# A change to a kernel

A Trainium2 kernel in Tile for eight cores. Each change is traced through the code before it is run; then its result is given, and at the end why.

## The inputs

From the reference program:

~~~python
kernel_name = 'mk_audio_tower_d1_tok_audfeat768_r4_d629cf'
~~~

The reference program's inputs, by name, type and shape, before any split over the cores:

~~~text
x: bfloat16 [64, 375, 192]
L0_tok_w: bfloat16 [192, 192]
L0_attn_w_qkv: bfloat16 [576, 192]
L0_attn_b_qkv: bfloat16 [576]
L0_attn_w_proj: bfloat16 [192, 192]
L0_attn_b_proj: bfloat16 [192]
L0_attn_sw_qkv: bfloat16 [576]
L0_attn_sw_proj: bfloat16 [192]
L0_attn_s_a1: bfloat16 [1]
L0_attn_s_attn: bfloat16 [1]
L0_attn_s_a2: bfloat16 [1]
L0_attn_s_a3: bfloat16 [1]
L0_ffn_scale: bfloat16 [192]
L0_ffn_gate_w: bfloat16 [16, 192]
L0_ffn_gate_b: bfloat16 [16]
L0_ffn_w1: bfloat16 [16, 192, 384]
L0_ffn_b1: bfloat16 [16, 384]
L0_ffn_w2: bfloat16 [16, 192, 192]
L0_ffn_b2: bfloat16 [16, 192]
~~~

## The kernel

This version passes the check below. Parts that the changes do not touch are left out, as marked.

~~~python
import math
import numpy as np
import concourse.bass as bass
from concourse import mybir
DT = mybir.dt
A = mybir.AluOpType
AF = mybir.ActivationFunctionType
AX = mybir.AxisListType
NB = 8
N = 187
C = 192
E = 16
H = 12
W = 192
NPAIR = 4
# ... lines 16 to 28 stand in the diff
    const = np.zeros((128, 132), np.float32)
    const[:, :128] = np.eye(128, dtype=np.float32)
    p = np.arange(128)
    const[:, 128] = (p // 16) % 2 == 0
    const[:, 129] = (p // 16) % 2 == 1
    const[16:18, 130] = 1.0
    const_t = nc.inline_tensor(const)
# ... lines 36 to 44 stand in the diff
        bigp = pool("big", 2)
        ffp = pool("ffp", 3)
        dramp = pool("dram", 2, bass.MemoryType.DRAM)
        ps_mn = pool("ps_mn", 3, PS)
        ps_ff = pool("ps_ff", 3, PS)
        ps_sm = pool("ps_sm", 2, PS)
        def psum(pl, name):
            return pl.tile([128, 512], f32, name=name)
        def many(nm, shape, dt, n=2):
            return [cp.tile(shape, dt, name=f"{nm}{i}") for i in range(n)]
        xin = many("xin", [128, 3, 2, C], bf)
        for t in xin:
            V.memset(t[:, 2, :, :], 0.0)
        def load_x(pr):
# ... lines 59 to 96 stand in the diff
        V.tensor_copy(idb[:], id32)
        V.tensor_copy(idh[:], id32)
        idh256 = cp.tile([128, 128], f16, name="idh256")
        V.tensor_scalar(idh256[:], id32, 256.0, None, A.mult)
        K = cp.tile([128, 96], f32, name="K")
        nk = [0]
        def sv():
            nk[0] += 1
            return K[:, nk[0] - 1:nk[0]]
        def ts(in0, s1, s2=None, op0=A.mult, op1=None, o=None):
            o = sv() if o is None else o
            if op1 is None:
# ... lines 109 to 135 left out
        V.tensor_copy(s4, sc16[:])
# ... lines 137 to 148 left out
        off = ts(tt(Bf, x0, A.mult), -0.5, op0=A.add)
# ... lines 150 to 154 left out
        G.tensor_tensor(sig, q1, hb[:], A.pow)
        nsx = tt(ts(sig, -1.0), x0, A.mult)
        tb = tt(ts(x0, 2.0, -0.5, A.mult, A.add), ts(b_i, 0.5), A.subtract)
        sqb = tt(sig, tb, A.mult)
        kk = tt(tt(b_i, b_i, A.mult), rc, A.mult)
        kk = ts(kk, -64.0, 256.0, A.mult, A.add)
        s3d = ts(s3, 2.0)
        osc = tt(tt(s1, r2_, A.mult), ts(c_i, 0.5, 0.5, A.mult, A.min), A.mult)
        assert nk[0] <= 96
        w1a = cp.tile([128, 8, 6, 128], bf, name="w1a")
        w1b = cp.tile([128, 8, 6, 128], bf, name="w1b")
        w2c = cp.tile([128, 8, 3, C], bf, name="w2c")
        b2t = cp.tile([16, C], bf, name="b2t")
        def load_w():
            G.memset(w1b[64:128], 0.0)
            w1v = ins["L0_ffn_w1"].rearrange("(q t) k (h r) -> t h k q r", t=2, h=2)
            b1v = ins["L0_ffn_b1"].rearrange("(q t) (h r) -> t h q r", t=2, h=2)
# ... lines 172 to 185 stand in the diff
        xT1b = many("xT1b", [66, 384], f16)
        for t in xT1b:
            G.memset(t[64:66, :], 1.0)
        tT1b = many("tT1b", [128, 384], f16)
        for t in tT1b:
            G.memset(t[64:128, :], 0.0)
            G.memset(t[64:65, :], 1.0)
        vmain = many("vmain", [128, 2, H, 32], bf)
        vtail = many("vtail", [128, 2, 2, H, 32], bf)
        for t in vmain + vtail:
            G.memset(t[:], 0.0)
# ... lines 197 to 211 left out
        def transpose_in(dst, lo, hi, src, r):
            for t in range(2):
                T.transpose(dst[0:r, t * W:t * W + 128], src[:, t, lo:hi], idh[:])
            T.transpose(bmaj(dst[0:r, :])[:, :, 128:192], src[:, 2, lo:hi], idh[:])
        sas = {}
        def stage_a(pr):
            pp = pr % 2
            X = V if pr == 0 else G
            xt = xin[pp]
            db = w1p.tile([128, 3, C], f16, name="db")
            V.tensor_tensor(db[:], xt[:, :, 0, :], xt[:, :, 1, :], A.subtract)
            df = w1p.tile([128, 3, C], f32, name="df")
            xs = w1p.tile([128, 3, C], f32, name="xs")
            X.tensor_tensor(df[:], xt[:, :, 0, :], xt[:, :, 1, :], A.subtract)
            yield
            p0 = ps_sm.tile([128, 2, 512], f16, name="p0", tag="ps")
            for t in range(3):
                T.transpose(p0[:, 0, t * 128:(t + 1) * 128], db[:, t, 0:128], idh[:])
            for t in range(3):
                T.transpose(p0[0:64, 1, t * 128:(t + 1) * 128], db[:, t, 128:192], idh[:])
# ... lines 232 to 234 left out
            S.copy(dT0[:], p0[:, 0, 0:384])
            S.copy(dT1[:], p0[0:64, 1, 0:384])
            X.tensor_tensor(xs[:], xt[:, :, 0, :], xt[:, :, 1, :], A.add)
# ... lines 238 to 240 left out
            for grp in ((0, 1), (2,)):
                pz = psum(ps_sm, "ps")
                for i, t in enumerate(grp):
                    T.matmul(pz[:, i * C:(i + 1) * C], dT0[:, t * 128:(t + 1) * 128], wt[:, 0, :], start=True, stop=False)
                    T.matmul(pz[:, i * C:(i + 1) * C], dT1[:, t * 128:(t + 1) * 128], wt[0:64, 1, :], start=False, stop=True)
                pzs.append(pz)
            yield
            for grp, pz in zip(((0, 1), (2,)), pzs):
                S.activation(th[:, grp[0]:grp[-1] + 1, :], pz[:, 0:C * len(grp)].rearrange("p (t c) -> p t c", c=C), AF.Tanh, bias=0.0, scale=0.5)
            yield
            hh = wk.tile([128, 3, C], f32, name="hh")
            X.tensor_tensor(hh[:], th[:], df[:], A.mult)
            X.tensor_tensor(hh[:], hh[:], xs[:], A.add)
            yield
            if pr:
                yield
                yield
            mv = bn(hh, "l1")
            rs = wk.tile([128, 3], f32, name="l1rs")
            V.tensor_scalar(rs[:], mv[:, :, 1], 4e-5, None, A.add)
            yield
            G.tensor_tensor(rs[:], rs[:], nhalf[:, 0:3], A.pow)
# ... lines 263 to 274 left out
            S.copy(xT0[:], p0[:])
            S.copy(xT1[0:64, :], p1[:])
# ... lines 277 to 302 left out
            for grp in range(2):
                pv = psum(ps_sm, "ps")
                for i in range(2):
                    if grp == 0:
                        cols = slice(i * W, i * W + 128)
                        outs_ = [pv[:, i * C:(i + 1) * C]]
                    else:
                        cols = slice(i * W + 128, i * W + 192)
# ... lines 311 to 329 left out
        class Unit:
            def __init__(self, k):
                self.k, self.pr, self.bb, self.u = k, k // 4, (k % 4) // 2, k % 2
                self.sa = sas[self.pr]
                self.hps = HPS[self.u]
                self.y = ybuf[k % 2]
            def qk(self, lo, hi):
                u, bb, y, hps = self.u, self.bb, self.y, self.hps
                qm, qt, km = self.sa["qm"], self.sa["qt"], self.sa["km"]
                groups = [("m", (i,)) for i in range(3)]
                groups += [("t", g) for g in (((0, 1), (2,)) if u == 0 else ((0,), (1,), (2,)))]
                for kind, grp in groups[lo:hi]:
                    ps = psum(ps_mn, "ps")
                    n = 0
                    for i in grp:
                        hp = hps[i]
                        ck, g = hp // 4, hp % 4
                        R = slice(32 * g, 32 * g + 32)
                        rhs = km[R, ck, bb * W:bb * W + N]
                        ls = [qm[R, par, ck, bb, :] for par in range(2)] if kind == "m" else [qt[R, ck, bb, :, :].rearrange("p a n -> p (a n)")]
                        for l in ls:
                            T.matmul(ps[:, n * W:n * W + N], l, rhs, start=True, stop=True, tile_position=(32 * g, 0))
                            n += 1
                    d0 = 2 * grp[0] if kind == "m" else 6 + grp[0]
                    S.activation(y[:, d0:d0 + n, 0:N], ps[:, 0:n * W].rearrange("p (t m) -> p t m", m=W)[:, :, 0:N], AF.Relu, bias=128.0, scale=cq)
            def d1a(self):
                y = self.y
                mx1 = w1p.tile([128, 9, 96], i16, name="mx1")
                V.tensor_tensor(mx1[:], y[:, :, 0:96], y[:, :, 96:192], A.max)
                mx2 = w1p.tile([128, 9, 48], i16, name="mx2")
                V.tensor_tensor(mx2[:], mx1[:, :, 0:48], mx1[:, :, 48:96], A.max)
                mx = w1p.tile([128, 9], f32, name="mx")
                V.tensor_reduce(mx[:], mx2[:], AX.X, A.max)
                mo = w1p.tile([128, 9, 2], f16, name="mo")
                V.tensor_scalar(mo[:], mx[:].unsqueeze(2).to_broadcast([128, 9, 2]), 255.0, off, A.min, A.subtract)
                self.v = bigp.tile([128, 9, W], f16, name="v", tag="v")
                V.tensor_tensor(self.v[:].rearrange("p t (o d) -> p t o d", d=2), y[:].rearrange("p t (o d) -> p t o d", d=2),
                                mo[:].unsqueeze(2).to_broadcast([128, 9, W // 2, 2]), A.subtract)
            def d1b(self):
                vv = self.v[:].rearrange("p t m -> p (t m)")
                vu = vv.bitcast(u16)
                V.tensor_scalar(vu, vv, off, kF, A.min, A.mult)
                self.tq = bigp.tile([128, 9 * W], f16, name="tq", tag="tq")
                V.tensor_scalar(self.tq[:].bitcast(u16), vu, 0x3FF, 0x3C00, A.bitwise_and, A.bitwise_or)
                V.tensor_scalar(vu, vu, 0x7C00, None, A.bitwise_and)
            def sq(self):
                S.activation(self.tq[:], self.tq[:], AF.Square, bias=sqb, scale=nsx)
                G.tensor_scalar(self.tq[:], self.tq[:], 1.0, kk, A.mult, A.add)
            def d3(self):
                v = self.v
                vv = v[:].rearrange("p t m -> p (t m)")
                V.tensor_tensor(vv, self.tq[:], vv, A.mult)
                s1t = w1p.tile([128, 9, 96], f16, name="s1t")
                V.tensor_tensor(s1t[:], v[:, :, 0:96], v[:, :, 96:192], A.add)
                s2t = w1p.tile([128, 9, 48], f16, name="s2t")
                V.tensor_tensor(s2t[:], s1t[:, :, 0:48], s1t[:, :, 48:96], A.add)
                ss = w1p.tile([128, 9], f32, name="ss")
                V.tensor_reduce(ss[:], s2t[:], AX.X, A.add)
                V.reciprocal(ss[:], ss[:])
                self.dg = w1p.tile([128, 9, 128], f16, name="dg")
                G.tensor_tensor(self.dg[:], idh256[:].unsqueeze(1).to_broadcast([128, 9, 128]), ss[:].unsqueeze(2).to_broadcast([128, 9, 128]), A.mult)
            def tr(self):
                v, dg = self.v, self.dg
                self.et = bigp.tile([128, 14, 128], f16, name="et", tag="et")
                for b0 in range(0, 14, 4):
                    nb = min(4, 14 - b0)
                    ps = psum(ps_mn, "ps")
                    for i in range(nb):
                        k_ = b0 + i
                        if k_ < 9:
                            T.matmul(ps[:, i * 128:(i + 1) * 128], v[:, k_, 0:128], dg[:, k_, :], start=True, stop=True)
                        else:
                            for hf in range(2):
                                t_ = min(2 * (k_ - 9) + hf, 8)
                                T.matmul(ps[64 * hf:64 * hf + 64, i * 128:(i + 1) * 128], v[:, t_, 128:192], dg[:, t_, :], start=True, stop=True)
                    S.copy(self.et[:, b0:b0 + nb, :], ps[:, 0:nb * 128].rearrange("p (a b) -> p a b", b=128))
            def d5(self):
                et = self.et
                self.aa = bigp.tile([128, 14, 128], f16, name="aa", tag="aa")
                V.tensor_scalar(self.aa[:], et[:], 0.5 * GAM, 256.0 * GAM, A.mult, A.add)
                au = self.aa[:].bitcast(u16)
                V.tensor_tensor(au, et[:].bitcast(u16), au, A.subtract)
                V.tensor_scalar(au, au, 0x7C00, None, A.bitwise_and)
                self.co = bigp.tile([128, 14, 128], f16, name="co", tag="co")
                V.tensor_scalar(self.co[:], et[:], 256.0 * 2.0 / 3.0, 1.0, A.is_gt, A.mult)
            def av(self):
                u, bb = self.u, self.bb
                vm, vt = self.sa["vm"], self.sa["vt"]
                self.po = po = psum(ps_mn, "ps")
                for i, hp in enumerate(self.hps):
                    for par in range(2):
                        h = 2 * hp + par
                        j = h % 4
                        base = 0 if h // 4 == u else W
                        for seg in range(2):
                            if seg == 0:
                                o = po[32 * j:32 * j + 32, base:base + 128]
                                t, cols, bt, hf = 2 * i + par, slice(0, 128), 9 + i, par
                            else:
                                o = po[32 * j:32 * j + 32, base + 128:base + 192]
                                t, cols, bt, hf = 6 + i, slice(64 * par, 64 * par + 64), 12 + i // 2, i % 2
                            ops = []
                            for srct in (self.aa, self.co):
                                ops.append((vm[:, bb, h, :], srct[:, t, cols]))
                                ops.append((vt[:, bb, hf, h, :], srct[:, bt, cols]))
                            for n_, (l_, r_) in enumerate(ops):
                                T.matmul(o, l_, r_, start=(n_ == 0), stop=(n_ == len(ops) - 1), tile_position=(0, 32 * j))
            def oi(self):
                u, bb, po, oq = self.u, self.bb, self.po, self.sa["oq"]
                oi = w1p.tile([128, 2, W], i8, name="oi")
                hr = slice(64 * u, 64 * u + 64)
                S.activation(oi[:, 0, :], po[:, 0:W], AF.Identity, bias=cst[:, 130:131] if u == 0 else 0.0, scale=osc)
                S.activation(oi[hr, 1, :], po[hr, W:2 * W], AF.Identity, bias=0.0, scale=osc[hr, :])
                G.tensor_copy(oq[:, u, bb, :], oi[:, 0, :])
                G.tensor_copy(oq[hr, 2, bb, :], oi[hr, 1, :])
        scs = {}
        def stage_c(pr):
            pp = pr % 2
            hh, oq = sas[pr]["hh"], sas[pr]["oq"]
            pzs = []
            for grp in ((0, 1), (2,)):
                pz = psum(ps_sm, "ps")
                for i, t in enumerate(grp):
                    if t < 2:
                        parts = [(pz[:, i * C:(i + 1) * C], t, slice(0, 128))]
                    else:
                        parts = [(pz[64 * b:64 * b + 64, 0:C], b, slice(128, 192)) for b in range(2)]
                    for o, b, cols in parts:
                        for c3 in range(3):
                            T.matmul(o, oq[:, c3, b, cols], wpT[:, c3, :], start=(c3 == 0), stop=(c3 == 2))
                pzs.append(pz)
# ... lines 461 to 463 left out
            for grp, pz in zip(((0, 1), (2,)), pzs):
                n = len(grp)
                V.tensor_tensor(pi[:, grp[0]:grp[-1] + 1, :], pz[:, 0:n * C].rearrange("p (t c) -> p t c", c=C),
                                vrow[:, 1:2, :].to_broadcast([128, n, C]), A.mult)
            h2 = wk.tile([128, 3, C], f32, name="h2")
            V.scalar_tensor_tensor(h2[:], pi[:], s3d, hh[:], A.mult, A.add)
# ... lines 470 to 472 left out
            V.tensor_scalar(pw_[:, 0, :], mv[:, :, 1], 4e-5, None, A.add)
            V.tensor_scalar(pw_[:, 1, :], mv[:, :, 1], 1.0 + 1e-5, 4e-10, A.mult, A.add)
            yield
            rr = wk.tile([128, 2, 3], f32, name="rr")
            G.tensor_tensor(rr[:], pw_[:], nhalf[:, 0:6].rearrange("p (a b) -> p a b", a=2), A.pow)
            yield
            nm = wk.tile([128, 2, 3], f32, name="nm")
            V.scalar_tensor_tensor(nm[:], mv[:, :, 0].unsqueeze(1).to_broadcast([128, 2, 3]), -1.0, rr[:], A.mult, A.mult)
            V.tensor_scalar(rr[:, 0, :], rr[:, 0, :], 0.5, None, A.add)
            yield
            tn = w1p.tile([128, 3, C], f16, name="tn", tag="tn")
            for t in range(3):
                S.activation(tn[:, t, :], h2[:, t, :], AF.Identity, bias=nm[:, 1, t:t + 1], scale=rr[:, 1, t:t + 1])
            for t in range(3):
                G.tensor_scalar(h2[:, t, :], h2[:, t, :], rr[:, 0, t:t + 1], nm[:, 0, t:t + 1], A.mult, A.add)
            yield
            p0 = ps_sm.tile([128, 2, 512], f16, name="p0", tag="ps")
            for t in range(3):
                T.transpose(p0[:, 0, t * 128:(t + 1) * 128], tn[:, t, 0:128], idh[:])
            for t in range(3):
                T.transpose(p0[0:64, 1, t * 128:(t + 1) * 128], tn[:, t, 128:192], idh[:])
# ... lines 494 to 496 left out
            S.activation(tT0[:], p0[:, 0, 0:384], AF.Copy, scale=fsc[:, 0:1])
            S.activation(tT1[0:64, :], p0[0:64, 1, 0:384], AF.Copy, scale=fsc[0:64, 1:2])
            yield
            pg = psum(ps_sm, "ps")
            for t in range(3):
                T.matmul(pg[:, t * 16:t * 16 + 16], tT0[:, t * 128:(t + 1) * 128], gw0[:], start=True, stop=False)
                T.matmul(pg[:, t * 16:t * 16 + 16], tT1[:, t * 128:(t + 1) * 128], gw1[:], start=False, stop=True)
# ... lines 504 to 512 left out
            V.tensor_tensor(tg[:], gg[:], m8[:, :, 0:1].to_broadcast([128, 3, 16]), A.subtract)
            V.tensor_tensor(msk[:], gg[:], m8[:, :, 3:4].to_broadcast([128, 3, 16]), A.is_ge)
            yield
            S.activation(tg[:], tg[:], AF.Tanh, bias=0.0, scale=0.5)
            yield
            V.scalar_tensor_tensor(msk[:], tg[:], 1.0, msk[:], A.add, A.mult)
            V.tensor_scalar(tg[:], tg[:], -1.0, 1.0, A.mult, A.add)
# ... lines 520 to 522 left out
            V.tensor_reduce(zs[:], msk[:], AX.X, A.add)
            V.reciprocal(zs[:], zs[:])
            wb = wk.tile([128, 3, 16], bf, name="wb")
            V.tensor_tensor(wb[:], msk[:], zs[:].unsqueeze(2).to_broadcast([128, 3, 16]), A.mult)
            yield
            pw = ps_sm.tile([16, 384], bf, name="pw", tag="ps")
            for t in range(3):
                T.transpose(pw[:, t * 128:(t + 1) * 128], wb[:, t, :], idb[:])
            yield
# ... lines 532 to 546 stand in the diff
            def __init__(self, pr, q):
                self.pr, self.q, self.sc = pr, q, scs[pr]
            def mm(self):
                q, tT0, tT1 = self.q, self.sc["tT0"], self.sc["tT1"]
                self.sg = ffp.tile([128, 3, 384], f16, name="sg", tag="sg")
                self.lg = ffp.tile([128, 3, 384], f16, name="lg", tag="lg")
                for j in range(3):
                    for half in range(2):
                        pf = psum(ps_ff, "ps")
                        T.matmul(pf[:, 0:384], w1a[:, q, 3 * half + j, :], tT0[:], start=True, stop=False)
                        T.matmul(pf[:, 0:384], w1b[:, q, 3 * half + j, :], tT1[:], start=False, stop=True)
                        if half == 0:
                            S.activation(self.sg[:, j, :], pf[:, 0:384], AF.Silu, bias=0.0, scale=ALPHA)
                        else:
                            S.activation(self.lg[:, j, :], pf[:, 0:384], AF.Relu, bias=7.0 / ALPHA, scale=1.0 / ALPHA)
            def ew(self, eng):
                sg, lg = self.sg, self.lg
                gq = self.sc["gb"][self.q // 4][:, self.q % 4, :, :]
                V.tensor_scalar(sg[:], sg[:], KS, None, A.min)
                V.tensor_scalar(lg[:], lg[:], 14.0 / ALPHA, -6.0 / ALPHA, A.min, A.add)
                V.tensor_tensor(sg[:], sg[:], lg[:], A.mult)
                eng.tensor_tensor(gq, sg[:], gq, A.mult)
        def stage_y(pr, hq):
            sc = scs[pr]
            h2, g_, wT = sc["h2"], sc["gb"][hq], sc["wT"]
            if hq:
                ob = w1p.tile([128, 3, C], bf, name="ob")
                sc["ob"] = ob
            for grp in ((0, 1), (2,)):
                pz = psum(ps_sm, "ps")
                n = len(grp)
                for i, t in enumerate(grp):
                    cols = slice(t * 128, (t + 1) * 128)
                    o = pz[:, i * C:(i + 1) * C]
                    if hq == 0:
                        T.matmul(o, wT[:, cols], b2t[:], start=True, stop=False)
                    for q in range(4):
                        for j in range(3):
                            T.matmul(o, g_[:, q, j, cols], w2c[:, 4 * hq + q, j, :], start=(hq == 1 and q == 0 and j == 0), stop=(q == 3 and j == 2))
                    yield
                yield
                dst = (sc["ob"] if hq else h2)[:, grp[0]:grp[-1] + 1, :]
                V.tensor_tensor(dst, pz[:, 0:n * C].rearrange("p (t c) -> p t c", c=C), h2[:, grp[0]:grp[-1] + 1, :], A.add)
            yield
# ... lines 591 to 604 stand in the diff
            next(ga)
        prmT = cp.tile([128, 2, 16], f32, name="prmT")
        V.memset(prmT[:], 1.0)
        pa = ps_ff.tile([128, 2, 16], bf, name="pt0", tag="ps")
        T.transpose(pa[:, 0, :], prm[:, 0:128], idb[0:16, 0:16])
        T.transpose(pa[0:64, 1, :], prm[:, 128:192], idb[0:16, 0:16])
        V.tensor_copy(prmT[:, 0, :], pa[:, 0, :])
        V.tensor_copy(prmT[0:64, 1, :], pa[0:64, 1, :])
# ... lines 613 to 617 left out
        for kd in range(3):
            src = prmS[:, :, (0 if kd < 2 else 1):(4 if kd < 2 else 5):3]
            if kd < 2:
                V.tensor_scalar(qsb[:, kd, :, :], src, cst[:, 128 + kd:129 + kd], None, A.mult)
# ... lines 622 to 634 left out
        for ck, P_ in ((0, 128), (1, 64)):
            for g in range(3):
                V.tensor_scalar(wi[0:P_, ck, g, :], wnat[0:P_, ck, g, :], rsw[0:P_, ck, g:g + 1], None, A.mult)
        G.memset(wib[:, :, :, C:C + 2], 0.0)
        G.tensor_copy(wib[:, 0, :, 0:C], wi[:, 0, :, :])
        G.tensor_copy(wib[0:64, 1, :, 0:C], wi[0:64, 1, :, :])
# ... lines 641 to 644 left out
        for ck, P_ in ((0, 128), (1, 64)):
            for g in range(3):
                T.transpose(pa[:, g, ck * 128:ck * 128 + P_], wib[0:P_, ck, g, 0:128], idb[0:P_, 0:P_])
                T.transpose(pb[:, g, ck * 128:ck * 128 + P_], wib[0:P_, ck, g, 128:C + 2], idb[0:P_, 0:P_])
        V.tensor_copy(wqT0[:], pa[:].rearrange("p a b -> p (a b)"))
        S.copy(wqT1[:], pb[:].rearrange("p a b -> p (a b)"))
        wpi = bigp.tile([128, 2, C], i8, name="wpi", tag="tq")
        wpp = bigp.tile([128, 2, 12, 32], bf, name="wpp", tag="aa")
        G.memset(wpp[:], 0.0)
        for ck, P_ in ((0, 128), (1, 64)):
            V.tensor_scalar(wpi[0:P_, ck, :], wpn[0:P_, ck, :], rsw[0:P_, ck, 6:7], None, A.mult)
            G.tensor_copy(wpp[0:P_, ck, :, 0:16], wpi[0:P_, ck, :].rearrange("p (h d) -> p h d", d=16))
# ... lines 657 to 659 left out
        for ck, P_ in ((0, 128), (1, 64)):
            for c3 in range(3):
                T.transpose(pa[:, c3, ck * 128:ck * 128 + P_], wpp[0:P_, ck, 4 * c3:4 * c3 + 4, :].rearrange("p h d -> p (h d)"), idb[0:P_, 0:P_])
        V.tensor_copy(wpT[:], pa[:])
        vrow = cp.tile([128, 2, C], f32, name="vrow")
        V.tensor_scalar(vrow[:, 0, :], vr16[:, 0, :], r1, None, A.mult)
        V.tensor_scalar(vrow[:, 1, :], vr16[:, 1, :], s2, r3_, A.mult, A.mult)
        gw0 = cp.tile([128, 16], bf, name="gw0")
        gw1 = cp.tile([128, 16], bf, name="gw1")
        V.memset(gw1[:], 0.0)
        pa = ps_ff.tile([128, 2, 16], bf, name="pt0", tag="ps")
        T.transpose(pa[:, 0, :], gn[:, 0:128], idb[0:16, 0:16])
        T.transpose(pa[0:65, 1, :], gn[:, 128:193], idb[0:16, 0:16])
        V.tensor_copy(gw0[:], pa[:, 0, :])
        V.tensor_copy(gw1[0:65, :], pa[0:65, 1, :])
# ... lines 675 to 786 stand in the diff
~~~

## The check

Each version is built for the chip and then run in the instruction-level simulator with its race detector on. The run must end, and the outputs must be finite and agree with the reference within bounds. A version can fail by a data race, a semaphore race, a deadlock, NaN or inf, wrong values, a read of memory that it has not written, or a refusal by the build. The simulator fills memory that was never written with NaN and refuses most reads of bytes that still belong to an earlier tile. Tile gives a tile its slot at its first write; tiles of one tag take their slots in the order in which the code first writes them, while other ready work may be reordered; a deadlock over slots is found when the kernel is built.

## Change 1, to the kernel above

~~~diff
--- before.py
+++ after.py
@@ -16,13 +16,272 @@
 ALPHA = 1.702
 LIMIT = 7.0
 HPS = [[0, 4, 1], [2, 3, 5]]
+KEY = dict(a=-2.5, da=0.03, qk=-0.8, d1=0.0, d1b=0.1, sq=0.2, d3=0.4, tr=0.9, d5=1.1, av=1.4, oi=1.6, c=4.7, dc=0.02, f=6.0, df=0.5, ew=0.2, y=0.3)
+class View:
+    def __init__(self, tile, box, chain):
+        self.tile, self.box, self.chain = tile, box, chain
+    def _add(self, meth, *a, **k):
+        return View(self.tile, self.box, self.chain + ((meth, a, k),))
+    def __getitem__(self, i):
+        return self._add("__getitem__", i)
+    def rearrange(self, *a, **k):
+        return self._add("rearrange", *a, **k)
+    def bitcast(self, *a, **k):
+        return self._add("bitcast", *a, **k)
+    def unsqueeze(self, *a, **k):
+        return self._add("unsqueeze", *a, **k)
+    def to_broadcast(self, *a, **k):
+        return self._add("to_broadcast", *a, **k)
+    def partition_broadcast(self, *a, **k):
+        return self._add("partition_broadcast", *a, **k)
+    def real(self):
+        r = self.tile.get()
+        for meth, a, k in self.chain:
+            r = getattr(r, meth)(*a, **k)
+        return r
+    def cols(self):
+        n = 1
+        for lo, hi in self.box[1:]:
+            n *= hi - lo
+        return n
+class LTile:
+    def __init__(self, pool, shape, dtype, kw):
+        self.pool, self.shape, self.dtype, self.kw = pool, shape, dtype, kw
+        self.tag = (pool.name, kw.get("tag") or kw["name"])
+        self.t = None
+        self.hist = []
+        self.users = []
+    def get(self):
+        if self.t is None:
+            self.t = self.pool.p.tile(self.shape, self.dtype, **self.kw)
+            if not self.users and not self.pool.psum and not self.pool.now:
+                self.pool.early.setdefault(self.tag, []).append(self)
+        return self.t
+    def __getitem__(self, idx):
+        ix = idx if isinstance(idx, tuple) else (idx,)
+        box = []
+        for d, n in enumerate(self.shape):
+            i = ix[d] if d < len(ix) else slice(None)
+            if isinstance(i, slice):
+                lo, hi, _ = i.indices(n)
+                box.append((lo, hi))
+            else:
+                box.append((i, i + 1))
+        return View(self, tuple(box), (("__getitem__", (idx,), {}),))
+class LPool:
+    def __init__(self, p, name, bufs, psum, now):
+        self.p, self.name, self.bufs, self.psum, self.now = p, name, bufs, psum, now
+        self.early = {}
+    def tile(self, shape, dtype, **kw):
+        t = LTile(self, shape, dtype, kw)
+        if self.now:
+            t.get()
+        return t
+class Op:
+    __slots__ = ("eng", "dur", "lat", "calls", "acc", "key", "deps", "succ", "nd", "ready", "start", "allocs", "seq", "merge")
+def overlap(a, b):
+    for (l0, h0), (l1, h1) in zip(a, b):
+        if h0 <= l1 or h1 <= l0:
+            return False
+    return True
+def covers(a, b):
+    return all(l0 <= l1 and h0 >= h1 for (l0, h0), (l1, h1) in zip(a, b))
+def deref(x):
+    return x.real() if isinstance(x, View) else x
+class Recorder:
+    def __init__(self):
+        self.lazy = False
+        self.ops = []
+        self.key = 0.0
+        self.dkey = 0.0
+    def at(self, base, dkey=0.0):
+        self.key, self.dkey = base, dkey
+    def add(self, eng, dur, fn, reads, writes, lat=0.0, merge=None, cont=False):
+        if not self.lazy:
+            fn()
+            return
+        last = self.ops[-1] if self.ops else None
+        if merge is not None and last is not None and last.merge is merge and (cont or last.dur + dur < 1.3):
+            op = last
+            op.dur += dur
+        else:
+            op = Op()
+            op.eng, op.dur, op.lat, op.calls, op.acc, op.merge = eng, dur, lat, [], [], merge
+            op.key, op.seq = self.key, len(self.ops)
+            self.key += self.dkey
+            self.ops.append(op)
+        op.calls.append(fn)
+        for v in reads:
+            op.acc.append((v.tile, v.box, False))
+        for v in writes:
+            op.acc.append((v.tile, v.box, True))
+    def link(self):
+        tags = {}
+        for op in self.ops:
+            op.deps, op.succ, op.allocs = set(), [], []
+            for t, box, wr in op.acc:
+                if t.t is None and not t.users:
+                    if t.pool.psum:
+                        op.allocs.append(t)
+                    else:
+                        tags.setdefault(t.tag, []).append(t)
+                if not t.users or t.users[-1] is not op:
+                    t.users.append(op)
+                keep = []
+                for h in t.hist:
+                    o, b, w = h
+                    if (wr or w) and overlap(box, b):
+                        if o is not op:
+                            op.deps.add(o)
+                        if wr and covers(box, b):
+                            continue
+                    keep.append(h)
+                keep.append((op, box, wr))
+                t.hist = keep
+        for tag, tl in tags.items():
+            n = tl[0].pool.bufs
+            pre = tl[0].pool.early.get(tag, [])
+            tl = pre + tl
+            for i, t in enumerate(tl):
+                ws = [o for o in t.users if any(a is t and w for a, _, w in o.acc)]
+                for o in ws:
+                    if i > len(pre):
+                        o.deps.add(tl[i - 1].users[0])
+                    if i >= n:
+                        o.deps.update(tl[i - n].users)
+        for op in self.ops:
+            op.deps.discard(op)
+            for d in op.deps:
+                d.succ.append(op)
+    def plan(self):
+        import heapq
+        SEM = 0.2
+        cand = {}
+        busy = {}
+        slots = {}
+        left = {}
+        ev = []
+        for op in self.ops:
+            op.nd = len(op.deps)
+            op.ready = 0.0
+            cand.setdefault(op.eng, [])
+            busy.setdefault(op.eng, 0.0)
+            for t in op.allocs:
+                left[t] = len(t.users)
+                slots.setdefault(t.tag, [])
+        for op in self.ops:
+            if op.nd == 0:
+                heapq.heappush(ev, (0.0, op.seq, 0, op))
+        order = []
+        now = 0.0
+        while ev:
+            now = ev[0][0]
+            while ev and ev[0][0] <= now + 1e-9:
+                _, _, kind, o = heapq.heappop(ev)
+                if kind == 0:
+                    heapq.heappush(cand[o.eng], (o.key, o.seq, o))
+            for e, cl in cand.items():
+                if busy[e] > now + 1e-9 or not cl:
+                    continue
+                skip = []
+                pick = None
+                while cl:
+                    c = heapq.heappop(cl)
+                    ok = True
+                    for t in c[2].allocs:
+                        sl = slots[t.tag]
+                        n = t.pool.bufs
+                        if len(sl) >= n and left[sl[-n]] > now + 1e-9:
+                            ok = False
+                            break
+                    if ok:
+                        pick = c[2]
+                        break
+                    skip.append(c)
+                for c in skip:
+                    heapq.heappush(cl, c)
+                if pick is None:
+                    continue
+                o = pick
+                o.start = now
+                end = now + o.dur
+                busy[e] = end
+                order.append(o)
+                heapq.heappush(ev, (end, o.seq, 1, o))
+                for t in o.allocs:
+                    slots[t.tag].append(t)
+                    left[t] = 1e9
+                for x in o.succ:
+                    x.nd -= 1
+                    x.ready = max(x.ready, end + o.lat + (SEM if x.eng != e else 0.0))
+                    if x.nd == 0:
+                        heapq.heappush(ev, (x.ready, x.seq, 0, x))
+                seen = set()
+                for t, _, _ in o.acc:
+                    if t.pool.psum and t in left and t not in seen:
+                        seen.add(t)
+                        t.done = getattr(t, "done", 0) + 1
+                        if t.done == len(t.users):
+                            left[t] = end + SEM
+                            t.done = 0
+                            heapq.heappush(ev, (end + SEM, o.seq, 2, o))
+        assert len(order) == len(self.ops), (len(order), len(self.ops))
+        self.span = max(o.start + o.dur + o.lat for o in order)
+        return order
+class Eng:
+    def __init__(self, rec, eng, real):
+        self.rec, self.eng, self.real = rec, eng, real
+    def cost(self, meth, out, args):
+        n = out.cols()
+        e = self.eng
+        if e == "PE":
+            return 0.03 + n / 1700.0
+        if e == "ACT":
+            return 0.085 + n * 0.0009
+        small = all(getattr(v.tile.dtype, "size", None) == 2 or v.tile.dtype in SIXTEEN for v in args if isinstance(v, View)
+                    and (v.cols() > 32)) and not any(v.tile.pool.psum for v in args if isinstance(v, View))
+        if e == "DVE":
+            mode = 1
+            if small and meth == "tensor_tensor":
+                mode = 2
+            elif small and meth in ("tensor_scalar", "tensor_copy"):
+                mode = 4
+            elif meth == "tensor_reduce":
+                n = max(v.cols() for v in args if isinstance(v, View))
+            return 0.14 + n / (960.0 * mode)
+        if any(a is A.pow for a in args):
+            return 1.3
+        return 0.1 + n * (0.0019 if meth == "tensor_tensor" else 0.00083)
+    def __getattr__(self, meth):
+        fn = getattr(self.real, meth)
+        def call(*a, **k):
+            vals = list(a) + list(k.values())
+            out = a[0] if a else k["out"]
+            reads = [v for v in vals if isinstance(v, View) and v is not out]
+            lat = 0.0
+            merge = None
+            if self.eng == "SP":
+                dur, lat = 0.4, 2.2
+            else:
+                dur = self.cost(meth, out, vals)
+            if self.eng == "PE":
+                merge = out.tile
+            cont = meth == "matmul" and not k.get("start", True)
+            ow = [out] if isinstance(out, View) else []
+            def go():
+                fn(*[deref(v) for v in a], **{n: deref(v) for n, v in k.items()})
+            self.rec.add(self.eng, dur, go, reads, ow, lat, merge, cont)
+        return call
+SIXTEEN = (DT.bfloat16, DT.float16, DT.int16, DT.uint16)
 def input_shard_spec():
     return {"x": (("core_a", "core_b", "hbm"), None, None)}
 def kernel(tc, ins, outs):
     nc = tc.nc
     f32, bf, f16 = DT.float32, DT.bfloat16, DT.float16
     i16, u16, i8, i32 = DT.int16, DT.uint16, DT.int8, DT.int32
-    V, S, G, T = nc.vector, nc.scalar, nc.gpsimd, nc.tensor
+    rec = Recorder()
+    V, S, G, T = Eng(rec, "DVE", nc.vector), Eng(rec, "ACT", nc.scalar), Eng(rec, "POOL", nc.gpsimd), Eng(rec, "PE", nc.tensor)
+    SY, SD = Eng(rec, "SP", nc.sync), Eng(rec, "SP", nc.scalar)
     out = outs[0]
     PS = bass.MemoryType.PSUM
     x = ins["x"]
@@ -36,9 +295,9 @@
     from contextlib import ExitStack
     with ExitStack() as st:
         def pool(name, bufs, space=None):
-            if space is None:
-                return st.enter_context(tc.tile_pool(name=name, bufs=bufs))
-            return st.enter_context(tc.tile_pool(name=name, bufs=bufs, space=space))
+            kw = {} if space is None else {"space": space}
+            p = st.enter_context(tc.tile_pool(name=name, bufs=bufs, **kw))
+            return LPool(p, name, bufs, space == PS, name in ("const", "dram"))
         cp = pool("const", 1)
         wk = pool("work", 2)
         w1p = pool("work1", 1)
@@ -59,38 +318,38 @@
             xt = xin[pr % 2]
             for bb in range(2):
                 b = 2 * pr + bb
-                nc.sync.dma_start(xt[:, bb, :, :], x[b, 0:256, :].rearrange("(p t) c -> p t c", t=2))
-                nc.sync.dma_start(xt[64 * bb:64 * bb + 59, 2, :, :], x[b, 256:374, :].rearrange("(p t) c -> p t c", t=2))
+                SY.dma_start(xt[:, bb, :, :], x[b, 0:256, :].rearrange("(p t) c -> p t c", t=2))
+                SY.dma_start(xt[64 * bb:64 * bb + 59, 2, :, :], x[b, 256:374, :].rearrange("(p t) c -> p t c", t=2))
         cst = cp.tile([128, 132], f32, name="cst")
-        nc.sync.dma_start(cst[:], const_t[:])
+        SY.dma_start(cst[:], const_t[:])
         load_x(0)
         sc16 = cp.tile([128, 4], bf, name="sc16")
         for i, k in enumerate(["L0_attn_s_a1", "L0_attn_s_attn", "L0_attn_s_a2", "L0_attn_s_a3"]):
-            nc.scalar.dma_start(sc16[:, i:i + 1], ins[k][:].partition_broadcast(128))
+            SD.dma_start(sc16[:, i:i + 1], ins[k][:].partition_broadcast(128))
         prm = cp.tile([16, C], bf, name="prm")
         V.memset(prm[:], 1.0)
-        nc.scalar.dma_start(prm[0:3, :], ins["L0_attn_sw_qkv"][:].rearrange("(g c) -> g c", g=3))
-        nc.scalar.dma_start(prm[3:6, :], ins["L0_attn_b_qkv"][:].rearrange("(g c) -> g c", g=3))
-        nc.scalar.dma_start(prm[6:7, :], ins["L0_attn_sw_proj"][:].unsqueeze(0))
-        nc.scalar.dma_start(prm[7:8, :], ins["L0_attn_b_proj"][:].unsqueeze(0))
-        nc.scalar.dma_start(prm[8:9, :], ins["L0_ffn_scale"][:].unsqueeze(0))
+        SD.dma_start(prm[0:3, :], ins["L0_attn_sw_qkv"][:].rearrange("(g c) -> g c", g=3))
+        SD.dma_start(prm[3:6, :], ins["L0_attn_b_qkv"][:].rearrange("(g c) -> g c", g=3))
+        SD.dma_start(prm[6:7, :], ins["L0_attn_sw_proj"][:].unsqueeze(0))
+        SD.dma_start(prm[7:8, :], ins["L0_attn_b_proj"][:].unsqueeze(0))
+        SD.dma_start(prm[8:9, :], ins["L0_ffn_scale"][:].unsqueeze(0))
         wt = cp.tile([128, 2, C], bf, name="wt")
-        nc.sync.dma_start(wt[:, 0, :], ins["L0_tok_w"][0:128, :])
-        nc.sync.dma_start(wt[0:64, 1, :], ins["L0_tok_w"][128:192, :])
+        SY.dma_start(wt[:, 0, :], ins["L0_tok_w"][0:128, :])
+        SY.dma_start(wt[0:64, 1, :], ins["L0_tok_w"][128:192, :])
         wnat = bigp.tile([128, 2, 3, C], bf, name="wnat", tag="v")
         wqv = ins["L0_attn_w_qkv"].rearrange("(g p) c -> p g c", g=3)
-        nc.sync.dma_start(wnat[:, 0, :, :], wqv[0:128])
-        nc.sync.dma_start(wnat[0:64, 1, :, :], wqv[128:192])
+        SY.dma_start(wnat[:, 0, :, :], wqv[0:128])
+        SY.dma_start(wnat[0:64, 1, :, :], wqv[128:192])
         wpn = bigp.tile([128, 2, C], bf, name="wpn", tag="v")
-        nc.sync.dma_start(wpn[:, 0, :], ins["L0_attn_w_proj"][0:128, :])
-        nc.sync.dma_start(wpn[0:64, 1, :], ins["L0_attn_w_proj"][128:192, :])
+        SY.dma_start(wpn[:, 0, :], ins["L0_attn_w_proj"][0:128, :])
+        SY.dma_start(wpn[0:64, 1, :], ins["L0_attn_w_proj"][128:192, :])
         vr16 = bigp.tile([128, 2, C], bf, name="vr16", tag="v")
-        nc.sync.dma_start(vr16[:, 0, :], ins["L0_attn_sw_qkv"][384:576].partition_broadcast(128))
-        nc.sync.dma_start(vr16[:, 1, :], ins["L0_attn_sw_proj"][:].partition_broadcast(128))
+        SY.dma_start(vr16[:, 0, :], ins["L0_attn_sw_qkv"][384:576].partition_broadcast(128))
+        SY.dma_start(vr16[:, 1, :], ins["L0_attn_sw_proj"][:].partition_broadcast(128))
         load_x(1)
         gn = cp.tile([16, C + 1], bf, name="gn")
-        nc.sync.dma_start(gn[:, 0:C], ins["L0_ffn_gate_w"][:, :])
-        nc.sync.dma_start(gn[:, C:C + 1], ins["L0_ffn_gate_b"][:].unsqueeze(1))
+        SY.dma_start(gn[:, 0:C], ins["L0_ffn_gate_w"][:, :])
+        SY.dma_start(gn[:, C:C + 1], ins["L0_ffn_gate_b"][:].unsqueeze(1))
         id32 = cst[:, 0:128]
         idb = cp.tile([128, 128], bf, name="idb")
         idh = cp.tile([128, 128], f16, name="idh")
@@ -172,14 +431,14 @@
             for t in range(2):
                 for h_ in range(2):
                     for dst, cs_, rs_ in ((3 * h_ + t, slice(0, 128), slice(0, 128)), (3 * h_ + 2, slice(64 * t, 64 * t + 64), slice(128, 192))):
-                        nc.sync.dma_start(w1a[:, :, dst, cs_], w1v[t, h_, 0:128, :, rs_])
-                        nc.sync.dma_start(w1b[0:64, :, dst, cs_], w1v[t, h_, 128:192, :, rs_])
-                        nc.sync.dma_start(w1b[64:65, :, dst, cs_], b1v[t, h_, :, rs_].unsqueeze(0))
+                        SY.dma_start(w1a[:, :, dst, cs_], w1v[t, h_, 0:128, :, rs_])
+                        SY.dma_start(w1b[0:64, :, dst, cs_], w1v[t, h_, 128:192, :, rs_])
+                        SY.dma_start(w1b[64:65, :, dst, cs_], b1v[t, h_, :, rs_].unsqueeze(0))
             w2v = ins["L0_ffn_w2"].rearrange("(q t) i h -> q t i h", t=2)
             for j in range(2):
-                nc.sync.dma_start(w2c[:, :, j, :], w2v[:, j, 0:128, :].rearrange("q i h -> i q h"))
-                nc.sync.dma_start(w2c[64 * j:64 * j + 64, :, 2, :], w2v[:, j, 128:192, :].rearrange("q i h -> i q h"))
-            nc.sync.dma_start(b2t[:], ins["L0_ffn_b2"][:, :])
+                SY.dma_start(w2c[:, :, j, :], w2v[:, j, 0:128, :].rearrange("q i h -> i q h"))
+                SY.dma_start(w2c[64 * j:64 * j + 64, :, 2, :], w2v[:, j, 128:192, :].rearrange("q i h -> i q h"))
+            SY.dma_start(b2t[:], ins["L0_ffn_b2"][:, :])
         ybuf = many("ybuf", [128, 9, W], i16, 2)
         for y in ybuf:
             G.memset(y[:, :, N:W], -4000.0)
@@ -532,15 +791,15 @@
             wT = wk.tile([16, 384], f16, name="wT")
             V.tensor_copy(wT[:], pw[:])
             wdd = wd[pp]
-            nc.sync.dma_start(wdd[:], wT[:])
+            SY.dma_start(wdd[:], wT[:])
             gb = []
             wv = wdd[:].rearrange("(q t) n -> q t n", t=2)
             for hq in range(2):
                 g_ = w1p.tile([128, 4, 3, 384], f16, name=f"gb{hq}")
                 wq = wv[4 * hq:4 * hq + 4]
-                nc.sync.dma_start(g_[:, :, 0:2, :], wq.unsqueeze(0).to_broadcast([128, 4, 2, 384]))
+                SY.dma_start(g_[:, :, 0:2, :], wq.unsqueeze(0).to_broadcast([128, 4, 2, 384]))
                 for j in range(2):
-                    nc.sync.dma_start(g_[64 * j:64 * j + 64, :, 2, :], wq[:, j, :].unsqueeze(0).to_broadcast([64, 4, 384]))
+                    SY.dma_start(g_[64 * j:64 * j + 64, :, 2, :], wq[:, j, :].unsqueeze(0).to_broadcast([64, 4, 384]))
                 gb.append(g_)
             scs[pr] = dict(h2=h2, tT0=tT0, tT1=tT1, gb=gb, wT=wT)
         class Ffn:
@@ -591,14 +850,17 @@
         def stage_out(pr):
             ob = scs[pr]["ob"]
             ev = w1p.tile([128, 8, 3 * C], bf, name="ev")
-            with tc.collective(replica_groups=[list(range(8))], shared_outs=[ev[:]], sems=1) as cc:
-                (recv,) = cc.sems
-                cc.remote_dma_broadcast_einops(ev[:], ob[:].rearrange("p t c -> p (t c)"), remote_sem=recv, repeat="R p f -> S p R f")
-                cc.wait_inc(recv, 16, acquire=[ev[:]])
+            def bcast():
+                e_, o_ = ev.get()[:], ob.get()[:].rearrange("p t c -> p (t c)")
+                with tc.collective(replica_groups=[list(range(8))], shared_outs=[e_], sems=1) as cc:
+                    (recv,) = cc.sems
+                    cc.remote_dma_broadcast_einops(e_, o_, remote_sem=recv, repeat="R p f -> S p R f")
+                    cc.wait_inc(recv, 16, acquire=[e_])
+            rec.add("POOL", 4.0, bcast, [ob[:]], [ev[:]])
             ov = out.rearrange("(r b) n c -> n r b c", r=8)
             for bb in range(2):
-                nc.sync.dma_start(ov[0:128, :, 2 * pr + bb, :], ev[:, :, bb * C:(bb + 1) * C])
-                nc.sync.dma_start(ov[128:187, :, 2 * pr + bb, :], ev[64 * bb:64 * bb + 59, :, 2 * C:3 * C])
+                SY.dma_start(ov[0:128, :, 2 * pr + bb, :], ev[:, :, bb * C:(bb + 1) * C])
+                SY.dma_start(ov[128:187, :, 2 * pr + bb, :], ev[64 * bb:64 * bb + 59, :, 2 * C:3 * C])
             yield
         ga = stage_a(0)
         for _ in range(10):
@@ -675,112 +937,40 @@
         for _ in ga:
             pass
         load_w()
-        lane = []
-        def hop(n=1):
-            for _ in range(n):
-                while lane:
-                    try:
-                        next(lane[0])
-                        break
-                    except StopIteration:
-                        lane.pop(0)
+        rec.lazy = True
         NU = 4 * NPAIR
-        units = {}
-        def unit(k):
-            if not 0 <= k < NU:
-                return None
-            if k not in units:
-                units[k] = Unit(k)
-            return units[k]
+        def run(gen, base, span=0.0):
+            rec.at(base, span)
+            for _ in gen:
+                pass
+        def all_a(p_):
+            if p_ >= 2:
+                rec.at(4 * p_ - 6.0)
+                load_x(p_)
+            run(stage_a(p_), 4 * p_ + KEY["a"], KEY["da"])
+        all_a(1)
+        for p_ in range(NPAIR):
+            for k in range(4 * p_, 4 * p_ + 4):
+                u = Unit(k)
+                for piece, kk_ in ((lambda: u.qk(0, 6), "qk"), (u.d1a, "d1"), (u.d1b, "d1b"), (u.sq, "sq"), (u.d3, "d3"), (u.tr, "tr"), (u.d5, "d5"), (u.av, "av"), (u.oi, "oi")):
+                    rec.at(k + KEY[kk_], 0.005)
+                    piece()
+            run(stage_c(p_), 4 * p_ + KEY["c"], KEY["dc"])
+            if p_ + 2 < NPAIR:
+                all_a(p_ + 2)
+            for q in range(8):
+                f = Ffn(p_, q)
+                rec.at(4 * p_ + KEY["f"] + q * KEY["df"], 0.01)
+                f.mm()
+                rec.at(4 * p_ + KEY["f"] + q * KEY["df"] + KEY["ew"], 0.01)
+                f.ew(G if p_ < NPAIR - 1 or q in (0, 2, 4, 6) else V)
+                if q % 4 == 3:
+                    run(stage_y(p_, q // 4), 4 * p_ + KEY["f"] + q * KEY["df"] + KEY["y"])
+            run(stage_out(p_), 4 * p_ + KEY["f"] + 9 * KEY["df"])
+        rec.link()
+        order = rec.plan()
         ET = mybir.EngineType
-        lane.append(stage_a(1))
         with tc.manual_schedule(engines={ET.PE, ET.Activation, ET.DVE, ET.Pool}):
-            unit(0).qk(0, 6)
-            for s in range(NU + 1):
-                k, u = unit(s), unit(s - 1)
-                if s % 4 == 0 and s >= 8:
-                    lane.append(stage_y(s // 4 - 2, 0))
-                if s % 4 == 2 and s >= 10:
-                    lane.append(stage_y(s // 4 - 2, 1))
-                    lane.append(stage_out(s // 4 - 2))
-                if s % 4 == 2 and s // 4 + 2 < NPAIR:
-                    load_x(s // 4 + 2)
-                fq = []
-                if s >= 6:
-                    pf_ = (s - 6) // 4
-                    q0 = 2 * ((s - 6) % 4)
-                    if q0 == 0:
-                        while pf_ not in scs:
-                            hop()
-                    fq = [Ffn(pf_, q0), Ffn(pf_, q0 + 1)]
-                if s % 4 == 3 and s + 1 < NU:
-                    while s // 4 + 1 not in sas:
-                        hop()
-                kn = unit(s + 1)
-                if fq:
-                    fq[0].mm()
-                if k:
-                    k.d1a()
-                hop()
-                if kn:
-                    kn.qk(0, 2)
-                if k:
-                    k.d1b()
-                hop()
-                if u:
-                    u.tr()
-                hop()
-                if fq:
-                    fq[0].ew(G)
-                hop()
-                if k:
-                    k.sq()
-                if kn:
-                    kn.qk(2, 6)
-                hop()
-                if u:
-                    u.d5()
-                hop()
-                if fq and k:
-                    fq[1].mm()
-                hop()
-                if u:
-                    u.av()
-                hop()
-                if k:
-                    k.d3()
-                hop()
-                if fq and k:
-                    fq[1].ew(G)
-                hop()
-                if u:
-                    u.oi()
-                hop()
-                if u and u.k % 4 == 3:
-                    lane.append(stage_c(u.pr))
-                    if u.pr + 2 < NPAIR:
-                        lane.append(stage_a(u.pr + 2))
-                hop(2)
-            rest = [fq[1], Ffn(NPAIR - 2, 6), Ffn(NPAIR - 2, 7)]
-            for i, f in enumerate(rest):
-                f.mm()
-                hop(2)
-                f.ew(G if i < 2 else V)
-                hop(2)
-            while NPAIR - 1 not in scs:
-                hop()
-            lane.append(stage_y(NPAIR - 2, 1))
-            lane.append(stage_out(NPAIR - 2))
-            fs = [Ffn(NPAIR - 1, q) for q in range(8)]
-            fs[0].mm()
-            for q in range(8):
-                if q < 7:
-                    fs[q + 1].mm()
-                fs[q].ew(G if q in (2, 5) else V)
-                if q == 4:
-                    lane.append(stage_y(NPAIR - 1, 0))
-                hop(2)
-            lane.append(stage_y(NPAIR - 1, 1))
-            lane.append(stage_out(NPAIR - 1))
-            while lane:
-                hop()
+            for op in order:
+                for fn in op.calls:
+                    fn()
~~~

### Trace

1. Hunks in order.
 - Top hunk: adds `KEY`, `View`, `LTile`, `LPool`, `Op`, `Recorder`, `Eng`. `V,S,G,T` become recording wrappers, and `SY`, `SD` wrap the two DMA queues.
 - `pool`: returns an `LPool`, eager for "const" and "dram", with the same buffer counts.
 - Loads, `load_w`, `stage_c`, `stage_out`: DMAs go through `SY`/`SD`, and the broadcast becomes one recorded POOL op over `ob` and `ev`.
 - Tail: the lane schedule is replaced by recording in plain order, then `link`, `plan` and replay under `manual_schedule`. No shape, tag or semaphore count changes.

2. Prologue with `rec.lazy` False. `add` runs `fn()` at once, so each DMA or vector call still issues in place. `deref` turns every `View` in positional and keyword arguments into a real access pattern, and values such as `ins[...]` or immediates pass through. `get()` now creates a tile at its first access instead of at `tile()`. Since the slot comes at the first write, `wnat`, `wpn`, `vr16` (tag "v", two slots) keep their order. The prologue is unaffected.

3. Question: does a late closure see a changed variable? `go` captures `a` and `k`, which are locals of that one `call`. `lambda: u.qk(0, 6)` runs inside the same loop trip. `bcast` captures its own `ob` and `ev`. Closed.

4. Question: can replay reorder a read before its write? `link` compares boxes per tile, and `(wr or w) and overlap(box, b)` adds the dependency before a covered entry is dropped.
 - A chained slice such as `bmaj(dst[0:r, :])[:, :, 128:192]` has a box that is too big. A write with it may drop an earlier writer, but it depends on that writer, so a later reader still follows both.
 - In-place calls with one object, `V.tensor_scalar(au, au, ...)`, lose the read entry but keep the write entry, which conflicts with everything.
 - `self.tq[:]` given twice makes two Views, so the read stays.
 - `xin`, `ybuf` and `wd` carry their history across pairs, so unit 2's Relu into `ybuf[0]` follows unit 0's `d1a` reads.
 Tile adds the real semaphores from the replayed order. That closes value order for the printed accesses; the bodies left out are not decided here.

5. Question: can an accumulation group be torn apart? PE calls merge on `out.tile`, and `cont = meth == "matmul" and not k.get("start", True)` forces each start=False matmul into the op of its start. In `stage_y` 13 matmuls of 192 columns cost 13 x 0.143 = 1.86, above 1.3, yet all stay in one op. The next start opens a new op. Groups stay whole, and a group whose start clears `has_written` bits never interleaves with an open one in that bank. The Trainium skill's PSUM page says that such a start would hurt a group already open in the same bank and quadrant; none is open.

6. SBUF slots. For tile i of a tag, every writer depends on `tl[i - n].users` when `i >= n` and on `tl[i - 1].users[0]` when `i > len(pre)`. For "v", the prologue gives `pre` = three tiles, so unit 0's v is i=3 and unit 2's v is i=5, dependent on unit 0's d1a, d1b, d3 and tr ops. A last trip, unit 15, waits on unit 13 alike. One-slot tags: `gb0` of pair 1 is recorded after `stage_y(0, ...)`, so these edges point backwards. First-write order equals list order. No slot cycle among printed SBUF tiles.

7. PSUM slots. `allocs` attaches to the first op of a tile, and `plan` waits until `left[sl[-n]]` has passed, set when the last user is emitted. Question: can a second PE op of the same tile overtake the first? In `av` the groups cost 0.42 and 0.27. After four of them the op is 1.38, so the next start opens another op with disjoint boxes and no edge to the first. If the first is skipped for a slot, the second has an empty `allocs` and may be picked. The real tile then takes its slot earlier than planned, and PE waits for an older tile's evacuation. That evacuation is on ACT or DVE. A cycle needs that evacuation, or an op ahead of it in order, to wait on PE work emitted after the overtaker. That is possible in form; with this op 1.3 long and ACT choosing the lowest key, it is not shown to occur.

8. Question: can `plan` starve itself? `qk` ops depend only on `qm`, `qt`, `km`, so PE may fill the three ps_mn slots with unit j's groups. Their Relu into `ybuf` waits for `d1a(j-2)`, whose v waits for `tr(j-4)`, which needs a ps_mn slot.
 - At the start, units 0 and 1 take v without waiting for any tr, so qk 2 and 3 drain. Unit 4 also needs `stage_a(1)`.
 - In a middle trip, j=7, `tr(3)` has key 3.9 and qk(7) key 6.2, so tr wins every slot once ready. The jam needs qk(7) to hold three slots before that.
 - The times are near: dg takes about 2.3 on POOL, while the five or six Relus of unit 6 take about 2.3 on ACT plus PE refills.
 A jam would fail `assert len(order) == len(self.ops)` at build. The key values decide it, and the full timing cannot be formed with lines left out. The suspicion stays open as possible only.

9. Heap ties: tuples hold `seq` before the op, and equal tuples hold the same object, so no comparison of ops arises. All cores plan alike, so the four broadcasts match. `stage_out` of pair 1 reuses `ev` after the stores of pair 0 by the slot edges. Operands and engines are unchanged: G receives no PSUM operand in the printed lines.

10. Loop tail: `Ffn.ew` of pair 3 uses V for odd q. `stage_y(p, 0)` is recorded after q=3 and `stage_y(p, 1)` after q=7, so `ob` is full before `stage_out`. Each reader follows its writer.

11. Weighing: values and races close by the box edges and Tile's own waits. The riskiest new access is the first write of a ps_mn tile in replay, guarded by `if len(sl) >= n and left[sl[-n]] > now + 1e-9`. Its weak spots (steps 7 and 8) are schedule-dependent and not established. A pass is the more likely forecast, with a slot deadlock as the main alternative.

Verdict before the run: it passes the check (chance of passing: 64 in 100).

### Result

The version passed the check.

## Why change 1 passed

A near version deadlocked:

~~~text
concourse.bass_interp.DeadlockException: Deadlock detected!
Tile hh_1122 (needed by I-1123, InstTensorTensor from kernel.py::268) is waiting for a slot of tag 'hh' (without tag= or offset=, a tile's tag is its name) of pool 'work' (bufs=2); all of that tag's slots are held by hh_281, hh_568.
If the tiles on a line above must be live at the same time, raise bufs= for their tag or give some of them another tag.
Core 0, ins I-1145, InstTensorTensor from kernel.py::268 deadlocked waiting for instruction I-1123, InstTensorTensor from kernel.py::268 to complete in instruction I-1145
[cut]
~~~

From that version to this one (the hunks that bear on the fault; 2 others are left out):

~~~diff
--- before.py
+++ after.py
@@ -55,4 +55,6 @@
         if self.t is None:
             self.t = self.pool.p.tile(self.shape, self.dtype, **self.kw)
+            if not self.users and not self.pool.psum and not self.pool.now:
+                self.pool.early.setdefault(self.tag, []).append(self)
         return self.t
     def __getitem__(self, idx):
@@ -70,4 +72,5 @@
     def __init__(self, p, name, bufs, psum, now):
         self.p, self.name, self.bufs, self.psum, self.now = p, name, bufs, psum, now
+        self.early = {}
     def tile(self, shape, dtype, **kw):
         t = LTile(self, shape, dtype, kw)
@@ -136,10 +139,12 @@
                 keep.append((op, box, wr))
                 t.hist = keep
-        for tl in tags.values():
+        for tag, tl in tags.items():
             n = tl[0].pool.bufs
+            pre = tl[0].pool.early.get(tag, [])
+            tl = pre + tl
             for i, t in enumerate(tl):
                 ws = [o for o in t.users if any(a is t and w for a, _, w in o.acc)]
                 for o in ws:
-                    if i:
+                    if i > len(pre):
                         o.deps.add(tl[i - 1].users[0])
                     if i >= n:
~~~

The easiest place to break was a pooled SBUF tag whose first tiles are written before recording starts. `hh` sits in `work` with bufs=2, and `stage_a(0)` writes its tile in the prologue. `link` lists only tiles with `t.t is None and not t.users`, so that tile is missing from `tags`. In the near version the count `if i >= n:` therefore began at the first recorded tile. The third hh of the whole kernel was only the second one counted and got no edge to the last users of the prologue's tile. `plan` could then emit its writer, on POOL by `X = V if pr == 0 else G`, ahead of POOL work such as the `oq` copies, which the DVE read of the prologue's `hh` in `stage_c(0)` waits for. Its message shows this: `hh_1122` waits while `hh_281` and `hh_568` hold both slots. That `hh_281` is the prologue tile is likely, from its low number.

Here `get` puts such tiles into `self.pool.early`, and `tl = pre + tl` counts them. The third hh is now i=2, so `o.deps.update(tl[i - n].users)` places it after every recorded user of the prologue tile. `if i > len(pre):` only skips the ordering edge behind the early tiles. The rule comes from the code and the message: a replayed order must place a slot's last readers before its next first write wherever those readers wait for work that `manual_schedule` keeps behind that write, as the `oq` copies on POOL.

On a chip. No chip run of this version is shown, and a pass in the simulator leaves that open.

The trace in hindsight. The forecast was right; step 6 decided it, since it counts the `pre` tiles, though it used "v" and left out `hh`, the tag the near run shows.
Step 7's sizes are true: by `cost`, 128 columns give 0.105 and 64 give 0.068, so four-matmul groups cost 0.42 and 0.27; two pairs make 1.38, and 1.38 + 0.105 exceeds 1.3, so the next start does open another op.
False in step 8: "the five or six Relus of unit 6 take about 2.3 on ACT". Unit 6 has `u` = 0 and so five groups, four of 374 columns at 0.42 and one of 187 at 0.25, which make 1.94.
False in step 9: "Operands and engines are unchanged". The last pair's `ew` ran on G for q 2 and 5 and now does for q 0, 2, 4 and 6, and q 7 of the pair before it moved from V to G.
Step 6's "No slot cycle among printed SBUF tiles" was asserted after two tags.
The pass settles the doubts of steps 7 and 8 for this order: the assert held and the build found no slot cycle. Step 4 left unseen bodies open.

To carry over. When a hand-made scheduler reorders Tile code, check for each pooled tag that tiles first written before recording count among its bufs, so that each later first write follows the last users of the tile whose slot it takes.
